# A change to a kernel

A Trainium2 kernel in raw Bass. Each change is traced through the code before it is run; then its result is given, and at the end why.

## The inputs

From the reference program:

~~~python
kernel_name = 'mk_gnn_resnorm_d4_gnn_r8_32de70'
~~~

The reference program's inputs, by name, type and shape:

~~~text
x: float32 [6250, 128]
src: int32 [206250]
dst: int32 [206250]
edge_type_32: int32 [206250]
edge_weight: float32 [206250]
edge_weight1: float32 [206250, 1]
L0_gnn_W_msg_1: float32 [128, 128]
L0_gnn_b_msg_1: float32 [128]
L0_gnn_W_msg_2: float32 [128, 128]
L0_gnn_b_msg_2: float32 [128]
L0_gnn_W_msg_3: float32 [128, 128]
L0_gnn_b_msg_3: float32 [128]
L0_gnn_W_att_1: float32 [256, 1]
L0_gnn_b_att_1: float32 [1]
L0_gnn_W_att_2: float32 [256, 1]
L0_gnn_b_att_2: float32 [1]
L0_gnn_W_att_3: float32 [256, 1]
L0_gnn_b_att_3: float32 [1]
L0_gnn_W_c1: float32 [256, 128]
L0_gnn_b_c1: float32 [128]
L0_gnn_W_c2: float32 [128, 128]
L0_gnn_b_c2: float32 [128]
L1_gnn_W_proj: float32 [128, 128]
L1_gnn_w_edge: float32 [256]
L1_gnn_ln_gamma: float32 [128]
L1_gnn_ln_beta: float32 [128]
L2_gnn_weight: float32 [8, 128, 128]
L2_gnn_w_comp: float32 [32, 8]
L2_gnn_loop_weight: float32 [128, 128]
L2_gnn_h_bias: float32 [128]
L3_gnn_W: float32 [128, 128]
L3_gnn_b: float32 [128]
L3_gnn_gamma: float32 [128]
L3_gnn_beta: float32 [128]
~~~

## The kernel

This version passes the check below. Parts that the changes do not touch are left out, as marked.

~~~python
from contextlib import ExitStack
import numpy as np
import concourse.bass as bass
from concourse import mybir
F32 = mybir.dt.float32
BF16 = mybir.dt.bfloat16
I32 = mybir.dt.int32
U16 = mybir.dt.uint16
U8 = mybir.dt.uint8
U32 = mybir.dt.uint32
ALU = mybir.AluOpType
ACT = mybir.ActivationFunctionType
AX = mybir.AxisListType
P = 128
# ... lines 15 to 17 left out
WIN = 32
# ... lines 19 to 21 left out
GRP = 4
# ... lines 23 to 27 left out
HALF = WIN // 2
# ... lines 29 to 44 left out
RELS, BASES = 32, 8
# ... lines 46 to 54 left out
def bcast_mid(ap, n):
    return ap.unsqueeze(1).to_broadcast([ap.shape[0], n, ap.shape[1]])
# ... lines 57 to 76 left out
def on(ins, sem, value):
    if not isinstance(value, int) or value > 0:
        ins.wait_op(sem, value, "sem-ge")
    return ins
# ... lines 81 to 98 left out
def scope(nc, ctx):
    def sb(name, shape, dt=F32):
        return ctx.enter_context(nc.sbuf_tensor(name, shape, dt))
    def ps(name, shape, dt=F32):
        return ctx.enter_context(nc.psum_tensor(name, shape, dt))
    def sem(name):
        return ctx.enter_context(nc.semaphore(name))
    return sb, ps, sem
# ... lines 107 to 109 left out
        def _(pool):
            pool.sem_clear(range(sh.first_sem, SEM_END))
def build_constants(nc, sh):
    with ExitStack() as ctx:
        sb, ps, sem = scope(nc, ctx)
        zeroed, ident_ok, iota_ok = sem("zeroed"), sem("ident_ok"), sem("iota_ok")
        placed = sem("placed")
        block = ctx.enter_context(nc.Block())
        @block.gpsimd
        def _(pool):
            build_identity(nc, pool, sh.ident, zeroed, ident_ok)
            pool.iota(sh.iota[:], pattern=[[1, WIN]], base=0, channel_multiplier=0,
                      allow_small_or_imprecise_dtypes=True)
            pool.memset(sh.ones[:], 1.0)
            pool.memset(sh.eps[:], LN_EPS)
            pool.memset(sh.zero[:], 0.0)
            pool.iota(sh.lane[:], pattern=[[1, 1]], base=0, channel_multiplier=1,
                      allow_small_or_imprecise_dtypes=True)
        @block.vector
        def _(v):
            v.memset(sh.place[:], 0.0).then_inc(placed, 1)
            v.wait_ge(placed, 1)
            v.wait_ge(ident_ok, 1)
            v.tensor_copy(sh.ident_bf[:], sh.ident[:])
            for k in range(4):
                for q in range(4):
                    rows = slice(WIN * k, WIN * k + WIN)
                    v.tensor_copy(sh.place[rows, q, WIN * q:WIN * q + WIN], sh.ident[rows, rows])
# ... lines 138 to 141 left out
def build_tiles_and_tables(nc, sh, w, packed, win_dram, slot_dram, need_dram, block_dram):
# ... lines 143 to 146 left out
    with ExitStack() as ctx:
        sb, ps, sem = scope(nc, ctx)
# ... lines 149 to 241 left out
        block = ctx.enter_context(nc.Block())
# ... lines 243 to 298 left out
        def _(pool):
# ... lines 300 to 325 left out
            for k in range(BCHUNKS):
                pool.indirect_dma_start(
                    out=edge_rows[:, k, :], out_offset=None,
                    in_=w["dst"].rearrange("(a b) -> a b", b=ROW),
                    in_offset=bass.IndirectOffsetOnAxis(ap=row_i[:, k:k + 1], axis=0),
# ... lines 331 to 334 left out
            for k in range(CHUNKS):
                pool.indirect_dma_start(
                    out=raw[:, k].rearrange("p a b -> p (a b)"), out_offset=None,
                    in_=packed.rearrange("t k e -> t (k e)"),
                    in_offset=bass.IndirectOffsetOnAxis(ap=tile_off[:, k:k + 1], axis=0),
# ... lines 340 to 476 left out
        def _(v):
# ... lines 478 to 486 left out
            def finish_batch(i):
# ... lines 488 to 490 left out
                v.tensor_tensor(biased, psC[:, 0:BN].rearrange("p (j f) -> p j f", f=D),
                                bcast_mid(b3_row, BT), ALU.add).then_inc(biased_ok, 1)
                at_least(v, stored[b], 16 * (i // 2))
                terms = psC[:, BN:BN + 6 * BT].rearrange("p (j s k) -> p j s k", s=2, k=3)
                then(v.tensor_tensor(src_part, terms[:, :, 0, :], bcast_mid(b_att, BT), ALU.add))
# ... lines 496 to 500 left out
            def convert(k):
# ... lines 502 to 505 left out
                then(v.tensor_scalar(clipped, rel, 0.0, float(HALF - 1), op0=ALU.max, op1=ALU.min))
                then(v.tensor_tensor(rel, rel, clipped, ALU.is_equal))
                then(v.scalar_tensor_tensor(out=inside, in0=rel, scalar=FAR, in1=clipped,
                                            op0=ALU.mult, op1=ALU.add))
                then(v.tensor_tensor(near, inside, bcast_last(lift[:, chunks], P), ALU.add))
                then(v.tensor_scalar(inside, inside, -FAR, None, op0=ALU.add))
# ... lines 512 to 535 left out
            for k in range(BCHUNKS):
                then(v.tensor_scalar(less, edge_rows[:, k, :], thr_col[:, k:k + 1], 0.0,
                                     op0=ALU.is_lt, op1=ALU.add, accum_out=partial[:, k:k + 1]))
            v.wait_ge(const, 2)
            then(v.scalar_tensor_tensor(out=bound[:, 0:BCHUNKS], in0=row_f, scalar=float(ROW),
                                        in1=partial, op0=ALU.mult, op1=ALU.add))
# ... lines 542 to 546 left out
            then(v.tensor_scalar(edge_i[:, 1, :], ps_next, float(P - 1), None, op0=ALU.add))
# ... lines 548 to 552 left out
            then(v.tensor_tensor(npair, npair, some, ALU.mult))
            v.sem_inc(npair_ok, 1)
            then(v.tensor_scalar(cut, cut, 0.0, None, op0=ALU.is_gt))
            v.tensor_tensor(per_block[:, :, 0], cut, some, ALU.mult)
# ... lines 557 to 568 left out
            then(v.scalar_tensor_tensor(out=tile_f, in0=spare, scalar=float(TCOLS), in1=tile_f,
                                        op0=ALU.mult, op1=ALU.add))
            then(v.tensor_scalar(tile_f, tile_f, float(TILES), None, op0=ALU.min))
            v.tensor_copy(tile_off, tile_f).then_inc(off_ok, 1)
            then(v.scalar_tensor_tensor(out=block_f, in0=spare, scalar=-float(BCHUNKS * P), in1=block_of,
                                        op0=ALU.mult, op1=ALU.add))
            then(v.tensor_copy(block_i, block_f))
            v.tensor_scalar(base, block_f, float(HALF), None, op0=ALU.mult)
            then(v.tensor_scalar(odd_i, block_i, 1, None, op0=ALU.bitwise_and))
            then(v.tensor_copy(odd, odd_i))
            v.tensor_scalar(lift, odd, float(HALF), -FAR, op0=ALU.mult, op1=ALU.add)
            then(v.tensor_tensor(win_f, block_f, odd, ALU.subtract))
            then(v.tensor_scalar(win_f, win_f, 0.5, None, op0=ALU.mult))
# ... lines 582 to 591 left out
            then(v.tensor_scalar(last_i, last_i, float(PERIOD - 1), None, op0=ALU.is_equal))
            then(v.scalar_tensor_tensor(out=last_i, in0=turn_i, scalar=1.0, in1=last_i,
                                        op0=ALU.add, op1=ALU.mult))
            then(v.tensor_scalar(slot_i, tile_t, RING - 1, None, op0=ALU.bitwise_and))
            then(v.tensor_tensor(slot_i, slot_i, last_i, ALU.add))
# ... lines 597 to 599 left out
            then(v.tensor_scalar(last_i, last_i, float(APART_AT), None, op0=ALU.is_equal))
            then(v.scalar_tensor_tensor(out=last_i, in0=turn_i, scalar=float(RING + 2 - APART_AT % RING),
                                        in1=last_i, op0=ALU.add, op1=ALU.mult))
            then(v.tensor_tensor(slot_i, slot_i, last_i, ALU.add))
# ... lines 604 to 606 left out
            v.tensor_scalar(need_t[:], need_i, 1.0, float(GATHERS), op0=ALU.add,
# ... lines 608 to 615 left out
            v.tensor_scalar(free_i, ps_t[0:1, 0:GATHERS], 3.0, None, op0=ALU.add).then_inc(free_ok, 1)
# ... lines 617 to 712 left out
def windows_of(eng, nc, sh, name, row=None):
    return Table(eng, nc, f"{name}_window", sh.win_all if row is None else row, WINDOWS - 1)
def slots_of(eng, nc, sh, name, row=None, ahead=False):
# ... lines 716 to 735 left out
def gather_rows(pool, sh, layer, table, rows, slot_free):
    for g in range(GATHERS):
        if g >= RING_GROUPS:
            pool.wait_ge(slot_free, g - RING_GROUPS + 1)
        for t in range(GRP * g, GRP * g + GRP):
            if gathered_on_pool(layer, t):
                pool.indirect_dma_start(
                    out=rows[:, slot_of(t), :], out_offset=None, in_=table[:, :],
                    in_offset=bass.IndirectOffsetOnAxis(ap=sh.src_all[:, t:t + 1], axis=0),
# ... lines 745 to 806 left out
def pace_gathers(sp, sh, layer, used, slot_free, rows_ready, helper, w, scalar_rows=None):
# ... lines 808 to 825 left out
def add_up(v, sh, windows, out, summed, added, i, m, rows=P, width=AROW):
    n = group(i, m)
    into = windows.of(m)
    done, before = plus(v, n, 1), plus(v, n, 0)
    for u, window in enumerate(into):
# ... lines 831 to 833 left out
        ins = v.tensor_tensor(to, to, out[0:rows, m % 2, u, 0:width], ALU.add)
        if u == 0:
            on(ins, summed, done)
        else:
            on(ins, added[u - 1], done)
        ins.then_inc(added[u], 1)
class RelRows:
# ... lines 841 to 843 left out
    def load(self, act, sh, hotT_ok, n, m):
        at_least(act, hotT_ok, n - 3)
        pairs = sh.rel_rows[bass.ds(n * GRP, GRP), :].rearrange("(a t) e -> a (t e)", a=1)
        act.dma_start(self.rows[:, m % 4, :], pairs.to_broadcast([WIN, GRP * P])).then_inc(self.landed[m % 4], 16)
# ... lines 848 to 850 left out
class Turned:
    def __init__(self, sb, name, v, sh, rel, z_mm, hotT_ok):
        self.buf = sb(f"{name}_hotT", [WIN, 2, GRP * P], BF16)
        self.sh, self.rel, self.z_mm, self.hotT_ok = sh, rel, z_mm, hotT_ok
    def make(self, v, i, m):
# ... lines 856 to 858 left out
        on(v.tensor_scalar(self.buf[:, m % 2, :], self.rel.rows[:, m % 4, :], self.sh.lane[0:WIN, 0:1], None,
                           op0=ALU.is_equal), self.z_mm, two_ago).then_inc(self.hotT_ok, 1)
def attention_edges(nc, sh, w):
    with ExitStack() as ctx:
        sb, ps, sem = scope(nc, ctx)
        rows = sb("rows0", [P, SLOTS, TROW])
        helper = RowByRow(sb, sem, "l0", sh.table, rows)
# ... lines 866 to 874 stand in the diff
        hotT_ok, z_mm, z_ready = sem("hotT_ok"), sem("z_mm"), sem("z_ready")
        relu_ok, a_ready, hot_ok = sem("relu_ok"), sem("a_ready"), sem("hot_ok")
# ... lines 877 to 881 left out
        block = ctx.enter_context(nc.Block())
        ACT_ZERO = WINDOWS // 3 * AROW
        @block.sync
        def _(sp):
            wide.load(sp, sh)
            pace_gathers(sp, sh, 0, summed, slot_free, rows_ready, helper, w)
        @block.gpsimd
        def _(pool):
            gather_rows(pool, sh, 0, sh.table, rows, slot_free)
        @block.scalar
        def _(act):
            def weights(n, m):
# ... lines 894 to 896 left out
                act.activation(zr[:, b], z[:, b], ACT.Relu).then_inc(relu_ok, 1)
                act.wait_ge(relu_ok, n + 1)
                at_least(act, s_ready, n - 1)
                act.activation(a[:, b], zr[:, b], ACT.Exp).then_inc(a_ready, 1)
            slots = slots_of(act, nc, sh, "l0act", wide.slot)
            needs = Needs(act, nc, "l0act_need", sh.need_all)
            def take_terms(i, m):
# ... lines 904 to 908 left out
                at_least(act, z_mm, n - 1)
                act.wait_ge(rows_ready, need)
# ... lines 911 to 916 stand in the diff
            take_terms(None, 0)
            take_terms(None, 1)
            act.copy(sh.acc[:, 0:ACT_ZERO],
                     sh.zero[:, 0:1].to_broadcast([P, ACT_ZERO])).then_inc(zeroed, 1)
            weights(0, 0)
            @each_group(act)
            def _(i, m):
                n = group(i, m)
                weights(n + 1, m + 1)
                take_terms(i, m + 2)
                rel.load(act, sh, hotT_ok, n + 4, m + 4)
# ... lines 928 to 949 left out
            def _(i, m):
                terms(i, m + 1)
                n, b = group(i, m), m % 2
                found = slots.of(m, overtaken=True)
                pe.wait_ge(s_ready, n + 1)
                at_least(pe, added[GRP - 1], n - 1)
                for u, slot in enumerate(found):
                    mm = pe.matmul(out[:, b, u, 0:AROW], S[:, b, u].rearrange("p k d -> p (k d)"),
                                   flat[:, bass.ds(slot * TROW, AROW)], start=True, stop=True)
                mm.then_inc(summed, 1)
        @block.vector
        def _(v):
            windows = windows_of(v, nc, sh, "l0", wide.win)
            v.wait_ge(wide.landed, 32)
            def hot(i, m):
# ... lines 965 to 971 stand in the diff
                now = plus(v, n, 1)
                at_least(v, relu_ok, plus(v, n, -1))
                on(v.tensor_reduce(z[:, b], zps[:, b, 0:9 * GRP].rearrange("p (u s k) -> p u k s", s=3, k=3),
                                   axis=AX.X, op=ALU.add), z_mm, now).then_inc(z_ready, 1)
            def weigh(i, m):
# ... lines 977 to 979 left out
                on(v.tensor_tensor(S[:, b, :, 0:3, :],
                                   S[:, b, :, 3:4, :].to_broadcast([P, GRP, 3, WIN]),
                                   a[:, b].unsqueeze(3).to_broadcast([P, GRP, 3, WIN]),
# ... lines 983 to 988 stand in the diff
            scores(None, 0)
            weigh(None, 0)
            @each_group(v)
            def _(i, m):
                hot(i, m + 1)
                scores(i, m + 1)
                turned.make(v, i, m + 2)
                if not (i is None and m == 0):
                    add_up(v, sh, windows, out, summed, added, i, m - 1)
                if m % 4 == 0:
                    windows.load(i, m)
                weigh(i, m + 1)
            add_up(v, sh, windows, out, summed, added, None, GROUPS - 1)
class Chain:
    def __init__(self, eng, sem, turn=0, per_turn=0, base=0):
        self.eng, self.sem, self.start, self.per_turn = eng, sem, turn * per_turn + base, per_turn
# ... lines 1005 to 1012 left out
class Norm:
# ... lines 1014 to 1030 left out
    def apply(self, v, chain, y, turn):
        v.wait_ge(self.std_ok, turn + 1)
        chain.then(v.reciprocal(self.rstd[:], self.std[:]))
        for j in range(BT):
            ins = v.tensor_scalar(y[:, j, :], y[:, j, :], self.mean_var[:, j, 0:1],
                                  self.rstd[:, j:j + 1], op0=ALU.subtract, op1=ALU.mult)
# ... lines 1037 to 1050 left out
def set_zero(pool, sh, cols):
    return pool.tensor_copy(cols, sh.zero[0:cols.shape[0], 0:1].to_broadcast(list(cols.shape)))
def finish_attention(nc, sh, w):
    with ExitStack() as ctx:
        sb, ps, sem = scope(nc, ctx)
# ... lines 1056 to 1067 left out
        psA, psB, psC, psD = (ps(f"ps1{c}", [P, 1024]) for c in "ABCD")
# ... lines 1069 to 1077 left out
        block = ctx.enter_context(nc.Block())
# ... lines 1079 to 1091 left out
            def _(i, more):
                if more:
                    sp.wait_ge(x_T, i + 1)
                    sp.dma_start(x_rows, batch_rows(sh.xpad, i + 1)).then_inc(x_in, 16)
                sp.wait_ge(x1_ok, i + 1)
                sp.dma_start(batch_rows(sh.x1, i), y).then_inc(x1_out, 16)
            sp.wait_ge(x1_out, 16 * BATCHES)
        @block.gpsimd
        def _(pool):
            pool.wait_ge(inv_ok, 1)
            @each_batch(pool)
            def _(i):
                pool.wait_ge(norm_ok, i + 1)
                set_zero(pool, sh, sh.acc[0:2 * WIN, bass.ds(i * BW * AROW, BW * AROW)]).then_inc(cleared, 1)
                pool.wait_ge(cleared, i + 1)
# ... lines 1107 to 1164 left out
        def _(act):
            act.wait_ge(params, PARAMS)
            def first_part(i):
                act.wait_ge(hn, i + 1)
                act.copy(hnT[:], psB[:, 0:BN]).then_inc(hn_sb, 1)
# ... lines 1170 to 1173 left out
            def _(i, more):
                norm.scalar(act, sh, i)
                if more:
                    first_part(i + 1)
                act.wait_ge(h_mm, i + 1)
                at_least(act, stored, 16 * i)
                act.copy(table[:, :, 0:D], tiles_of(psB[:, 0:BN])).then_inc(feat_ok, 1)
                act.wait_ge(feat_ok, i + 1)
                act.wait_ge(terms_ok, i + 1)
                act.dma_start(batch_rows(sh.table1, i), table[:]).then_inc(stored, 16)
            act.wait_ge(stored, 16 * BATCHES)
        @block.vector
        def _(v):
# ... lines 1187 to 1195 left out
            once.then(v.scalar_tensor_tensor(out=inv[0:3 * WIN, :], in0=inv[0:3 * WIN, :],
                                             scalar=1.0 / 3.0, in1=inv_deg[0:3 * WIN, :],
                                             op0=ALU.mult, op1=ALU.mult))
# ... lines 1199 to 1202 left out
            def normalise_sums(i):
                at_least(v, hn, i)
                v.tensor_tensor(normed[:], window_slice(sh.acc, i * BW, AROW, BW)[0:3 * WIN, :, 0:D],
                                bcast_last(inv[0:3 * WIN, bass.ds(i * BW, BW)], D),
                                ALU.mult).then_inc(norm_ok, 1)
# ... lines 1208 to 1215 left out
            def _(i, more):
# ... lines 1217 to 1220 left out
                chain.then(v.tensor_tensor(y, tiles_of(psD[:, 0:BN]), bcast_mid(b_c2[:], BT), ALU.add))
# ... lines 1222 to 1248 left out
def softmax_edges(nc, sh, w):
    with ExitStack() as ctx:
        sb, ps, sem = scope(nc, ctx)
        rows = sb("rows1", [P, SLOTS, TROW])
# ... lines 1253 to 1259 stand in the diff
        leaky = sb("leaky1", [P, 2, GRP])
        a = sb("a1", [P, 2, GRP])
        w_all = sb("w_all1", [P, TCOLS])
# ... lines 1263 to 1268 stand in the diff
        w_in, top_ok, top_all, shift_link = sem("w_in"), sem("top_ok"), sem("top_all"), sem("shift_link")
        hotT_ok, z_mm, z_ok = sem("hotT_ok"), sem("z_mm"), sem("z_ok")
# ... lines 1271 to 1276 left out
        block = ctx.enter_context(nc.Block())
        @block.sync
        def _(sp):
            sp.dma_start(w_all[:], sh.w_dram).then_inc(w_in, 16)
            wide.load(sp, sh)
            pace_gathers(sp, sh, 1, summed, slot_free, rows_ready, helper, w)
            sp.wait_ge(w_in, 16)
        @block.gpsimd
        def _(pool):
            pool.wait_ge(top_ok, 1)
            pool.partition_all_reduce(top_both[:], top[:], P, bass.bass_isa.ReduceOp.max
                                      ).then_inc(top_all, 1)
            gather_rows(pool, sh, 1, sh.table1, rows, slot_free)
        @block.scalar
        def _(act):
# ... lines 1292 to 1299 left out
            def take_terms(i, m):
# ... lines 1301 to 1305 left out
                at_least(act, z_mm, n - 1)
                act.wait_ge(rows_ready, need)
# ... lines 1308 to 1313 stand in the diff
            take_terms(None, 0)
            take_terms(None, 1)
            weights(0, 0)
            @each_group(act)
            def _(i, m):
                n = group(i, m)
                weights(n + 1, m + 1)
                take_terms(i, m + 2)
                rel.load(act, sh, hotT_ok, n + 4, m + 4)
# ... lines 1323 to 1344 left out
            def _(i, m):
                terms(i, m + 1)
                n, b = group(i, m), m % 2
                found = slots.of(m, overtaken=True)
                pe.wait_ge(s_ready, n + 1)
                pe.wait_ge(ws_ok, n + 1)
                at_least(pe, added[GRP - 1], n - 1)
                for u, slot in enumerate(found):
                    mm = pe.matmul(out[0:2 * WIN, b, u, 0:AROW], S[:, b, u].rearrange("p k d -> p (k d)"),
                                   flat[:, bass.ds(slot * TROW, AROW)], start=True, stop=True)
                mm.then_inc(summed, 1)
        @block.vector
        def _(v):
            windows = windows_of(v, nc, sh, "l1", wide.win)
            v.wait_ge(wide.landed, 32)
            def scores(i, m):
# ... lines 1361 to 1364 left out
                v.tensor_reduce(pairs, zps[:, b, 0:3 * GRP].rearrange("p (u s) -> p u s", s=3),
                                axis=AX.X, op=ALU.add).then_inc(z_ok, 1)
            def leak(i, m):
# ... lines 1368 to 1371 left out
                on(v.scalar_tensor_tensor(out=leaky[:, b], in0=pairs, scalar=SLOPE, in1=pairs,
                                          op0=ALU.mult, op1=ALU.max), z_ok, now).then_inc(z_ready, 1)
            def hot(i, m):
                n, b = group(i, m), m % 2
# ... lines 1376 to 1382 stand in the diff
                                   ALU.mult), hot_ok, now).then_inc(ws_ok, 1)
            def weigh(i, m):
                n, b = group(i, m), m % 2
                now = plus(v, n, 1)
                on(v.tensor_tensor(S[:, b, :, 0, :], one_hots[:, b], bcast_last(a[:, b], WIN), ALU.mult),
                   a_ready, now).then_inc(s_ready, 1)
            v.tensor_reduce(top[:], sh.terms1[:].rearrange("p c k -> p k c"), axis=AX.X,
# ... lines 1390 to 1392 left out
            once.then(v.tensor_tensor(top[:, 0:1], top_both[:, 0:1], top_both[:, 1:2], ALU.add))
            once.then(v.scalar_tensor_tensor(out=top[:, 1:2], in0=top[:, 0:1], scalar=SLOPE,
                                             in1=top[:, 0:1], op0=ALU.mult, op1=ALU.max))
            once.then(v.tensor_scalar(sh.minus_shift[:], top[:, 1:2], -1.0, SHIFT_MARGIN,
                                      op0=ALU.mult, op1=ALU.add))
# ... lines 1398 to 1403 stand in the diff
            weigh(None, 0)
            @each_group(v)
            def _(i, m):
                scores(i, m + 1)
                hot(i, m + 1)
                leak(i, m + 1)
                turned.make(v, i, m + 2)
                if not (i is None and m == 0):
                    add_up(v, sh, windows, out, summed, added, i, m - 1, 2 * WIN)
                if m % 4 == 0:
                    windows.load(i, m)
                weigh(i, m + 1)
            add_up(v, sh, windows, out, summed, added, None, GROUPS - 1, 2 * WIN)
            last = Chain(v, far_link)
            last.then(v.tensor_scalar(far[:], sh.rel_all[:, 0:PAIRS], 0.0, NO_EDGE,
                                      op0=ALU.is_lt, op1=ALU.mult))
            last.then(v.tensor_tensor(far[:], far[:], z_all[:, 0:PAIRS], ALU.add))
            v.tensor_reduce(sh.best[:], far[:], axis=AX.X, op=ALU.max)
# ... lines 1422 to 1430 left out
def finish_softmax(nc, sh, w):
    with ExitStack() as ctx:
        sb, ps, sem = scope(nc, ctx)
# ... lines 1434 to 1441 left out
        deg = ps("deg2", [P, NODE_TILES])
# ... lines 1443 to 1451 left out
        block = ctx.enter_context(nc.Block())
# ... lines 1453 to 1471 left out
        def _(pool):
            pool.partition_all_reduce(best_all[:], sh.best[:], P, bass.bass_isa.ReduceOp.max
                                      ).then_inc(best_ok, 1)
        @block.tensor
        def _(pe):
            for q in range(4):
                col = sh.acc[WIN:2 * WIN, :].rearrange("p (c q f) -> p c q f", q=4, f=AROW)[:, :, q, D]
                mm = pe.matmul(deg[:], sh.place[WIN:2 * WIN, q, :], col, start=q == 0, stop=q == 3)
            mm.then_inc(deg_mm, 1)
        @block.scalar
        def _(act):
# ... lines 1483 to 1494 left out
            def clear(k):
                cols = slice(k * BW * AROW, (k + 1) * BW * AROW)
                act.copy(sh.acc[:, cols], sh.zero[:, 0:1].to_broadcast([P, BW * AROW])).then_inc(cleared, 1)
# ... lines 1498 to 1516 left out
        def _(v):
            once = Chain(v, small_link)
            v.wait_ge(best_ok, 1)
            v.scalar_tensor_tensor(out=score[:], in0=best_all[:], scalar=SLOPE, in1=best_all[:],
                                   op0=ALU.mult, op1=ALU.max).then_inc(score_ok, 1)
            v.wait_ge(small_ok, 1)
            once.then(v.tensor_scalar(small[:], small[:], 1e-6, None, op0=ALU.mult))
# ... lines 1524 to 1534 left out
            def divide_and_add(i):
                rows = rows_of(i)
                v.wait_ge(piece_in[piece_of[i]], GATHERED)
                chain.then(v.tensor_scalar(den[:, rows], sums[:, rows, D], small[:, 0:1], None, op0=ALU.add))
                chain.then(v.reciprocal(inv[:, rows], den[:, rows]))
                for c in range(BT * i, BT * i + BT):
                    ins = v.scalar_tensor_tensor(out=sums[:, c, 0:D], in0=sums[:, c, 0:D],
                                                 scalar=inv[:, c:c + 1], in1=x_all[:, c, :],
                                                 op0=ALU.mult, op1=ALU.add)
# ... lines 1544 to 1548 left out
            def prepare(i):
                rows = rows_of(i)
                invert_root(0, i)
                v.scalar_tensor_tensor(out=away[:, rows], in0=moments[0][:, rows, 0], scalar=-1.0,
                                       in1=std[0][:, rows], op0=ALU.mult, op1=ALU.mult).then_inc(root_ok, 1)
            def scale_and_shift(i):
                y = sums[:, rows_of(i), 0:D]
                v.wait_ge(normed, i + 1)
                chain.then(v.tensor_tensor(y, y, bcast_mid(gamma[:], BT), ALU.mult))
                v.tensor_tensor(y, y, bcast_mid(beta[:], BT), ALU.add).then_inc(shifted, 1)
            def add_input(i):
                rows = rows_of(i)
                v.wait_ge(gelu_ok, i + 1)
                chain.then(v.tensor_tensor(x_all[:, rows, :], sums[:, rows, 0:D], x_all[:, rows, :], ALU.add))
                moments_of(1, i, x_all[:, rows, :])
            def normalise(i):
                invert_root(1, i)
                for c in range(BT * i, BT * i + BT):
                    ins = v.tensor_scalar(x_all[:, c, :], x_all[:, c, :], moments[1][:, c, 0:1],
                                          std[1][:, c:c + 1], op0=ALU.subtract, op1=ALU.mult)
# ... lines 1569 to 1583 left out
def relation_edges(nc, sh, w):
    with ExitStack() as ctx:
        sb, ps, sem = scope(nc, ctx)
        rows, still = sb("rows2", [P, SLOTS, D]), sb("still2", [P, 2, GRP, D])
        helper = RowByRow(sb, sem, "l2", sh.x2, rows)
        one_hot = sb("one_hot2", [P, GRP, HALF])
        S = sb("S2", [P, 2, GRP, BASES, HALF])
        types, type_hot = sb("types2", [GRP * RELS, 4, P]), sb("type_hot", [GRP * RELS, 2, P], BF16)
# ... lines 1592 to 1604 stand in the diff
        type_ok, coef_mm, coef_ok, s_ready = sem("type_ok"), sem("coef_mm"), sem("coef_ok"), sem("s_ready")
        based, T_ok, summed, hot_ok = (sem(n) for n in ("based", "T_ok", "summed", "hot_ok"))
        plain_ok, split_ok, parts_ok = sem("plain_ok"), sem("split_ok"), sem("parts_ok")
        added = [sem(f"added{u}") for u in range(GRP)]
        block = ctx.enter_context(nc.Block())
        PARAMS = (2 + GRP) * 16
        assert GRP * RELS == P
        def load_types(act, n, j):
            at_least(act, type_ok, n - 3)
            pair_types = sh.type_rows[bass.ds(n * GRP, GRP), :]
            act.dma_start(types[:, j % 4, :],
                          pair_types.unsqueeze(1).to_broadcast([GRP, RELS, P])).then_inc(types_in[j % 4], 16)
        @block.sync
        def _(sp):
            sp.dma_start(w_base[:], w["L2_gnn_weight"].rearrange("b d f -> d b f")).then_inc(params, 16)
            sp.wait_ge(comp_zero, 1)
            for u in range(GRP):
                sp.dma_start(comp[RELS * u:RELS * u + RELS, BASES * u:BASES * u + BASES],
                             w["L2_gnn_w_comp"]).then_inc(params, 16)
            sp.dma_start(n_all[:], sh.n_dram).then_inc(params, 16)
            pace_gathers(sp, sh, 2, taken, slot_free, rows_ready, helper, w)
            sp.wait_ge(params, PARAMS)
        @block.gpsimd
        def _(pool):
            for u in range(GRP):
                at_least(pool, rel_ok, u)
                pool.iota(rel_id[RELS * u:RELS * u + RELS, :], pattern=[[1, 1]], base=0,
                          channel_multiplier=1, allow_small_or_imprecise_dtypes=True).then_inc(rel_ok, 1)
            gather_rows(pool, sh, 2, sh.x2, rows, slot_free)
        @block.scalar
        def _(act):
            slots, needs = slots_of(act, nc, sh, "l2"), Needs(act, nc, "l2_need", sh.need_all)
            flat = rows[:].rearrange("p r c -> p (r c)")
            def take_rows(i, m):
# ... lines 1639 to 1643 left out
                act.wait_ge(rows_ready, need)
                at_least(act, based, n - 1)
# ... lines 1646 to 1651 stand in the diff
            take_rows(None, 1)
            @each_group(act, EVEN_FIRST)
            def _(i, m):
                n = group(i, m)
                act.wait_ge(based, n + 1)
                if m % 2 == 0 and not (i is None and m < 4):
                    act.wait_ge(summed, halves(i, m) - 1)
                for u in range(GRP):
                    ins = act.copy(T[:, m // 2 % 2, :, m % 2, u, :],
                                   per_base[:, m % 2, u, :].rearrange("p (b d) -> p b d", d=HALF))
                ins.then_inc(T_ok, 1)
                load_types(act, n + 4, m)
                take_rows(i, m + 2)
# ... lines 1665 to 1667 left out
        def _(pe):
            def coefficients(n, b):
                pe.wait_ge(type_ok, n + 1)
                at_least(pe, coef_ok, n)
                pe.matmul(coef_ps[:], type_hot[:, b, :], comp_parts[:].rearrange("p s k -> p (s k)"), start=True,
                          stop=True).then_inc(coef_mm, 1)
            def over_bases(n, b):
                pe.wait_ge(T_ok, n + 1)
                at_least(pe, added[GRP - 1], n - 3)
                for k in range(BASES):
                    mm = pe.matmul(summed_ps[:, b, 0:2 * GRP * HALF], w_base[:, k, :],
                                   T[:, b, k].rearrange("p g u d -> p (g u d)"),
                                   start=k == 0, stop=k == BASES - 1)
# ... lines 1681 to 1699 left out
        def _(v):
            blocks = Table(v, nc, "l2_block", sh.block_all, BLOCKS - 1)
            def type_one_hot(i, m):
                two_ago = plus(v, group(i, m), -1)
                v.wait_ge(types_in[m % 4], fours(i, m) * 16 + 16)
                on(v.tensor_scalar(type_hot[:, m % 2], types[:, m % 4, :], rel_id[:, 0:1], None,
                                   op0=ALU.is_equal), coef_mm, two_ago).then_inc(type_ok, 1)
            def add_blocks(i, m):
# ... lines 1708 to 1711 left out
                for u, window in enumerate(into):
                    to = window_slice(sh.acc, window, HALF)
                    if u == 0:
                        at_least(v, added[GRP - 1], before)
                    at = HALF * (GRP * (m % 2) + u)
                    ins = v.tensor_tensor(to, to, summed_ps[:, m // 2 % 2, at:at + HALF], ALU.add)
                    if u == 0:
                        on(ins, summed, done)
                    else:
                        on(ins, added[u - 1], last)
                    ins.then_inc(added[u], 1)
            def weigh(i, m):
                n, b = group(i, m), m % 2
# ... lines 1725 to 1745 stand in the diff
            v.sem_inc(parts_ok, 1)
            type_one_hot(None, 0)
            @each_group(v, EVEN_FIRST)
            def _(i, m):
                weigh(i, m)
                type_one_hot(i, m + 1)
                if not (i is None and m < 4):
                    add_blocks(i, m - 4)
                if m % 4 == 3:
                    blocks.load(i, m - 3)
# ... lines 1756 to 1759 left out
def finish_relations(nc, sh, w):
    with ExitStack() as ctx:
        sb, ps, sem = scope(nc, ctx)
# ... lines 1763 to 1769 left out
        psA, psB, psC, psD = (ps(f"ps3{c}", [P, 1024]) for c in "ABCD")
# ... lines 1771 to 1777 left out
        block = ctx.enter_context(nc.Block())
        @block.sync
        def _(sp):
            rows = sh.x2.rearrange("(c p) f -> p c f", p=P)
            sp.dma_start(x_all[:, 0:BT, :], rows[:, 0:BT, :]).then_inc(first_in, 16)
            sp.dma_start(w_loop[:], w["L2_gnn_loop_weight"]).then_inc(params, 16)
            sp.dma_start(w3[:], w["L3_gnn_W"]).then_inc(params, 16)
            sp.dma_start(bias[:], row_of(w["L2_gnn_h_bias"])).then_inc(params, 16)
            sp.dma_start(x_all[:, BT:NODE_TILES, :], rows[:, BT:NODE_TILES, :]).then_inc(rest_in, 16)
            @each_batch(sp)
            def _(i):
                sp.wait_ge(x3_kept, i + 1)
                sp.dma_start(batch_rows(sh.x3, i), x_all[:, bass.ds(i * BT, BT), :]).then_inc(x3_out, 16)
            sp.wait_ge(x3_out, 16 * BATCHES)
# ... lines 1792 to 1806 left out
            def _(i, more):
                if more:
                    set_apart(i + 1)
                clear(i)
                pool.wait_ge(x3_ok, i + 1)
                pool.tensor_copy(x_all[:, bass.ds(i * BT, BT), :], y).then_inc(x3_kept, 1)
# ... lines 1813 to 1845 left out
        def _(act):
            act.wait_ge(deg_ok, 1)
            act.activation(root[:], deg[:], ACT.Sqrt).then_inc(root_ok, 1)
            def copy_sums(i):
                at_least(act, mixed, i)
                act.copy(sums[:], sh.acc[:, bass.ds(i * BN, BN)]).then_inc(sums_ok, 1)
# ... lines 1852 to 1854 left out
            def _(i, more):
# ... lines 1856 to 1860 left out
                act.copy(x3T[:], psC[:, 0:BN]).then_inc(x3T_sb, 1)
# ... lines 1862 to 1871 left out
        def _(v):
            once = Chain(v, setup)
            once.then(v.tensor_scalar(deg[:], sh.weight_sum[:], 1.0, None, op0=ALU.add))
# ... lines 1875 to 1878 left out
            v.tensor_tensor(sh.dinv[:], root[:], above[:], ALU.mult).then_inc(dinv_ok, 1)
# ... lines 1880 to 1887 left out
            def _(i, more):
# ... lines 1889 to 1893 left out
                chain.then(v.tensor_tensor(y, tiles_of(psB[:, 0:BN]), bcast_mid(bias[:], BT), ALU.add))
# ... lines 1895 to 1897 left out
                chain.then(v.scalar_tensor_tensor(out=y, in0=y, scalar=0.0, in1=x_rows,
                                                  op0=ALU.max, op1=ALU.add))
# ... lines 1900 to 1905 left out
def convolution_edges(nc, sh, w):
    with ExitStack() as ctx:
        sb, ps, sem = scope(nc, ctx)
        rows = sb("rows3", [P, SLOTS, D])
# ... lines 1910 to 1919 stand in the diff
        added = [sem(f"added{u}") for u in range(GRP)]
        block = ctx.enter_context(nc.Block())
        @block.sync
        def _(sp):
            sp.dma_start(w_all[:], sh.w_dram).then_inc(w_in, 16)
            pace_gathers(sp, sh, 3, summed, slot_free, rows_ready, helper, w, scalar_rows)
            sp.wait_ge(w_in, 16)
        @block.gpsimd
        def _(pool):
            gather_rows(pool, sh, 3, sh.table3, rows, slot_free)
# ... lines 1930 to 1935 stand in the diff
            @each_group(pe)
            def _(i, m):
# ... lines 1938 to 1948 left out
                mm.then_inc(summed, 1)
        @block.vector
# ... lines 1951 to 1962 stand in the diff
            weigh(None, 0)
            @each_group(v)
            def _(i, m):
                weigh(i, m + 1)
                if not (i is None and m == 0):
                    add_up(v, sh, windows, out, summed, added, i, m - 1, WIN, D)
                if m % 4 == 0:
                    windows.load(i, m)
            add_up(v, sh, windows, out, summed, added, None, GROUPS - 1, WIN, D)
def finish_convolution(nc, sh, w, result):
    with ExitStack() as ctx:
        sb, ps, sem = scope(nc, ctx)
# ... lines 1975 to 1981 left out
        total = ps("total4", [P, 2, 512])
# ... lines 1983 to 1987 left out
        block = ctx.enter_context(nc.Block())
# ... lines 1989 to 1999 left out
            def _(i, more):
                sp.wait_ge(done, i + 1)
                if more:
                    sp.dma_start(batch_rows(result, i), y[:, bass.ds(i * BT, BT), :]).then_inc(stored, 16)
# ... lines 2004 to 2008 left out
        def _(pool):
            pool.affine_select(out=real[:], in_=sh.ones[:, 0:1], compare_op=ALU.is_gt, fill=0.0,
                               base=N - FULL * P, pattern=[[0, 1]], channel_multiplier=-1
                               ).then_inc(real_ok, 1)
        @block.tensor
        def _(pe):
            for k, (of, ready) in enumerate(((y, y_ok), (own, squared))):
                @staggered(pe)
                def _(i, more):
                    pe.wait_ge(ready, i + 1)
                    for j in range(BT):
                        row = of[:, bass.ds(i * BT + j, 1), :].rearrange("p a f -> p (a f)")
                        mm = pe.matmul(total[:, k, 0:D], sh.ones[:], row,
                                       start=isinstance(i, int) and i + j == 0,
                                       stop=not more and j == BT - 1)
                    mm.then_inc(total_ok, 1)
        @block.scalar
        def _(act):
            @each_batch(act)
            def _(i):
                rows = bass.ds(i * BT, BT)
                act.wait_ge(centred, i + 1)
                act.activation(own[:, rows, :], y[:, rows, :], ACT.Square).then_inc(squared, 1)
            act.wait_ge(var_in, 1)
            act.activation(scale[:], scale[:], ACT.Sqrt, bias=sh.eps[:, 0:1]).then_inc(root_ok, 1)
            @each_batch(act)
            def _(i):
                norm.scalar(act, sh, i)
        @block.vector
        def _(v):
            def mask_padding(chain, i):
                if isinstance(i, int) and i > 0:
                    chain.then(v.tensor_scalar(y[:, FULL, :], y[:, FULL, :], real[:, 0:1], None,
                                               op0=ALU.mult))
# ... lines 2043 to 2045 left out
            def _(i, more):
                chain = Chain(v, link1, i, 3)
                rows = bass.ds(i * BT, BT)
                v.wait_ge(first_in if isinstance(i, int) and i == 0 else rest_in, GATHERED)
                chain.then(v.tensor_tensor(y[:, rows, :], y[:, rows, :], own[:, rows, :], ALU.add))
                chain.then(v.tensor_tensor(y[:, rows, :], y[:, rows, :],
                                           bcast_last(sh.dinv[:, rows], D), ALU.mult))
                chain.then(v.tensor_tensor(y[:, rows, :], y[:, rows, :], bcast_mid(bias[:], BT), ALU.add))
                chain.close()
                mask_padding(chain, i)
                v.sem_inc(y_ok, 1)
            once = Chain(v, link2)
            v.wait_ge(total_ok, BATCHES)
            once.then(v.tensor_scalar(mean[:], total[:, 0, 0:D], 1.0 / N, None, op0=ALU.mult))
            @staggered(v)
            def _(i, more):
                chain = Chain(v, link3, i, 1)
                rows = bass.ds(i * BT, BT)
                chain.then(v.tensor_tensor(y[:, rows, :], y[:, rows, :], bcast_mid(mean[:], BT),
                                           ALU.subtract))
                chain.close()
                mask_padding(chain, i)
                v.sem_inc(centred, 1)
            v.wait_ge(total_ok, 2 * BATCHES)
            v.tensor_scalar(scale[:], total[:, 1, 0:D], 1.0 / N, None, op0=ALU.mult).then_inc(var_in, 1)
            v.wait_ge(root_ok, 1)
            once.then(v.reciprocal(scale[:], scale[:]))
            once.then(v.tensor_tensor(scale[:], scale[:], gamma[:], ALU.mult))
            v.wait_ge(x_in, 16)
            @each_batch(v)
            def _(i):
                chain = Chain(v, link4, i, 3 + NORM_LINKS)
                rows = y[:, bass.ds(i * BT, BT), :]
                chain.then(v.tensor_tensor(rows, rows, bcast_mid(scale[:], BT), ALU.mult))
                chain.then(v.tensor_tensor(rows, rows, bcast_mid(beta[:], BT), ALU.add))
                chain.then(v.scalar_tensor_tensor(out=rows, in0=rows, scalar=0.0,
                                                  in1=x3[:, bass.ds(i * BT, BT), :],
                                                  op0=ALU.max, op1=ALU.add))
                norm.vector(v, chain, rows, i)
                v.sem_inc(done, 1)
                chain.close()
def build(nc, w, result):
    def dram(name, shape, dt=F32):
        return nc.dram_tensor(name, shape, dt, kind="Internal").ap()
    with ExitStack() as ctx:
        sb, _, _ = scope(nc, ctx)
        sh = Shared()
        _, _, sem = scope(nc, ctx)
        sh.rows_in = sem("rows_in")
        sh.fetched = [sem(f"fetched{k}") for k in range(CHUNKS)]
        sh.gathered = [sem(f"gathered{q}") for q in range(RING_GROUPS)]
        sh.first_sem = sh.gathered[-1].num + 1
        sh.win_all, sh.slot_all = sb("win_all", [1, TCOLS], U8), sb("slot_all", [1, TCOLS], U8)
        sh.need_all, sh.free_all = sb("need_all", [1, TCOLS // GRP], U16), sb("free_all", [1, 408], I32)
        sh.block_all = sb("block_all", [1, TCOLS], U16)
        sh.ident_bf = sb("ident_bf", [P, P], BF16)
        sh.ident, sh.iota, sh.ones = sb("ident", [P, P]), sb("iota", [P, WIN]), sb("ones", [P, P])
        sh.eps, sh.place = sb("eps", [P, 1]), sb("place", [P, 4, P])
        sh.zero = sb("zero", [P, 1])
        sh.src_all, sh.rel_all = sb("src_all", [P, TILES], I32), sb("rel_all", [P, TCOLS], BF16)
        sh.rel_half = sb("rel_half", [P, TCOLS], BF16)
        sh.lane = sb("lane", [P, 1])
        sh.minus_shift, sh.best = sb("minus_shift", [P, 1]), sb("best_edge", [P, 1])
        sh.weight_sum, sh.dinv = sb("weight_sum", [P, NODE_TILES]), sb("dinv", [P, NODE_TILES])
        sh.acc = sb("acc", [P, WINDOWS * AROW])
        sh.xpad, sh.x1, sh.x2, sh.x3 = (dram(n, (NPAD, D)) for n in ("xpad", "x1", "x2", "x3"))
        sh.table, sh.table1 = dram("table0", (NPAD, TROW)), dram("table1_rows", (NPAD, TROW))
        sh.table3 = dram("table3_rows", (NPAD, D))
# ... lines 2114 to 2116 left out
        sh.win_wide, sh.slot_wide = dram("win_wide", (TCOLS,), I32), dram("slot_wide", (TCOLS,), I32)
        sh.type_rows, sh.rel_rows = dram("types_tiled", (TCOLS, P)), dram("rel_tiled", (TCOLS, P), BF16)
        sh.w_dram, sh.n_dram = dram("weights_tiled", (P, TCOLS)), dram("norms_tiled", (P, TCOLS))
# ... lines 2120 to 2153 left out
~~~

## The check

Each version is built for the chip and then run in the instruction-level simulator with its race detector on. The run must end, and the outputs must be finite and agree with the reference within bounds. A version can fail by a data race, a semaphore race, a deadlock, NaN or inf, wrong values, a read of memory that it has not written, or a refusal by the build. The simulator fills memory that was never written with NaN and refuses most reads of bytes that still belong to an earlier tile.

## Change 1, to the kernel above

~~~diff
--- before.py
+++ after.py
@@ -866,9 +866,13 @@
         flat = rows[:].rearrange("p r c -> p (r c)")
         flat_bf = flat.bitcast(BF16)
         S = sb("S0", [P, 2, GRP, 4, WIN])
-        z, zr, a = (sb(name, [P, 2, GRP, 3]) for name in ("z0", "zr0", "a0"))
+        z, zr = (sb(name, [P, 2, GRP, 3]) for name in ("z0", "zr0"))
         out = ps("out0", [P, 2, GRP, 256])
         zps = ps("zps0", [P, 2, 512])
+        beside = ps("beside0", [P, 512])
+        lanes = beside[:, 0:WIN]
+        a = beside[:, WIN:WIN + 6 * GRP].rearrange("p (b u k) -> p b u k", b=2, k=3)
+        lanes_ok = sem("lanes_ok")
         terms_of = sb("terms_of0", [P, 2, GRP, 9], BF16)
         taken = sem("taken")
         slot_free, rows_ready = sem("slot_free"), sem("rows_ready")
@@ -911,6 +915,7 @@
                 for u, slot in enumerate(found):
                     ins = act.copy(terms_of[:, b, u, :], flat_bf[:, bass.ds(slot * (2 * TROW) + 2 * (D + 1), 9)])
                 ins.then_inc(taken, 1)
+            act.copy(lanes, sh.iota[:]).then_inc(lanes_ok, 1)
             for n in range(4):
                 rel.load(act, sh, hotT_ok, n, n)
             act.wait_ge(wide.landed, 32)
@@ -965,7 +970,7 @@
                 n, b = group(i, m), m % 2
                 two_ago = plus(v, n, -1)
                 on(v.tensor_tensor(S[:, b, :, 3, :], bcast_last(sh.rel_all[:, bass.ds(n * GRP, GRP)], WIN),
-                                   bcast_mid(sh.iota[:], GRP), ALU.is_equal),
+                                   bcast_mid(lanes, GRP), ALU.is_equal),
                    summed, two_ago).then_inc(hot_ok, 1)
             def scores(i, m):
                 n, b = group(i, m), m % 2
@@ -983,6 +988,7 @@
                                    ALU.mult), a_ready, now).then_inc(s_ready, 1)
             for m in range(2):
                 turned.make(v, None, m)
+            v.wait_ge(lanes_ok, 1)
             hot(None, 0)
             v.memset(sh.acc[:, ACT_ZERO:], 0.0).then_inc(zeroed, 1)
             v.wait_ge(zeroed, 2)
@@ -1253,7 +1259,6 @@
         helper = RowByRow(sb, sem, "l1", sh.table1, rows)
         flat = rows[:].rearrange("p r c -> p (r c)")
         flat_bf = flat.bitcast(BF16)
-        one_hots = sb("one_hot1", [P, 2, GRP, WIN])
         S = sb("S1", [P, 2, GRP, 2, WIN])
         z_all = sb("z_all1", [P, TCOLS])
         far = sb("far1", [P, PAIRS])
@@ -1263,6 +1268,10 @@
         top, top_both = sb("top1", [P, 2]), sb("top_both", [P, 2])
         out = ps("out1", [P, 2, GRP, 256])
         zps = ps("zps1", [P, 2, 512])
+        beside = ps("beside1", [P, 512])
+        lanes = beside[:, 0:WIN]
+        one_hots = beside[:, WIN:WIN + 2 * GRP * WIN].rearrange("p (b u d) -> p b u d", b=2, d=WIN)
+        lanes_ok = sem("lanes_ok")
         terms_of = sb("terms_of1", [P, 2, GRP, 3], BF16)
         taken = sem("taken")
         slot_free, rows_ready = sem("slot_free"), sem("rows_ready")
@@ -1308,6 +1317,7 @@
                 for u, slot in enumerate(found):
                     ins = act.copy(terms_of[:, b, u, :], flat_bf[:, bass.ds(slot * (2 * TROW) + 2 * (D + 1), 3)])
                 ins.then_inc(taken, 1)
+            act.copy(lanes, sh.iota[:]).then_inc(lanes_ok, 1)
             for n in range(4):
                 rel.load(act, sh, hotT_ok, n, n)
             act.wait_ge(wide.landed, 32)
@@ -1376,7 +1386,7 @@
                 now, two_ago = plus(v, n, 1), plus(v, n, -1)
                 tiles = bass.ds(n * GRP, GRP)
                 on(v.tensor_tensor(one_hots[:, b], bcast_last(sh.rel_all[:, tiles], WIN),
-                                   bcast_mid(sh.iota[:], GRP), ALU.is_equal),
+                                   bcast_mid(lanes, GRP), ALU.is_equal),
                    s_ready, two_ago).then_inc(hot_ok, 1)
                 at_least(v, summed, two_ago)
                 on(v.tensor_tensor(S[:, b, :, 1, :], one_hots[:, b], bcast_last(w_all[:, tiles], WIN),
@@ -1398,6 +1408,7 @@
             for m in range(2):
                 turned.make(v, None, m)
             v.wait_ge(w_in, 16)
+            v.wait_ge(lanes_ok, 1)
             scores(None, 0)
             hot(None, 0)
             leak(None, 0)
@@ -1592,13 +1603,16 @@
         rel_id = sb("rel_id", [GRP * RELS, 1])
         comp = sb("comp", [GRP * RELS, GRP * BASES])
         comp_parts = sb("comp_parts", [GRP * RELS, 3, GRP * BASES], BF16)
-        coef, plain = sb("coef", [P, GRP, BASES]), sb("plain", [P, GRP * BASES])
         T = sb("T2", [P, 2, BASES, 2, GRP, HALF])
         w_base = sb("w_base", [P, BASES, D])
         n_all = sb("n_all2", [P, TCOLS])
         per_base = ps("per_base", [P, 2, GRP, BASES * HALF])
         coef_ps = ps("coef_ps", [P, 3 * GRP * BASES])
         summed_ps = ps("summed_ps", [P, 2, 512])
+        beside = ps("beside2", [P, 512])
+        lanes, plain = beside[:, 0:HALF], beside[:, HALF:HALF + GRP * BASES]
+        coef = beside[:, HALF + GRP * BASES:HALF + 2 * GRP * BASES].rearrange("p (u k) -> p u k", k=BASES)
+        lanes_ok = sem("lanes_ok")
         params, rel_ok, comp_zero = sem("params"), sem("rel_ok"), sem("comp_zero")
         slot_free, rows_ready, taken = sem("slot_free"), sem("rows_ready"), sem("taken")
         types_in = [sem(f"types_in{s}") for s in range(4)]
@@ -1646,6 +1660,7 @@
                 for u, slot in enumerate(found):
                     ins = act.copy(still[:, b, u, :], flat[:, bass.ds(slot * D, D)])
                 ins.then_inc(taken, 1)
+            act.copy(lanes, sh.iota[:, 0:HALF]).then_inc(lanes_ok, 1)
             for n in range(4):
                 load_types(act, n, n)
             take_rows(None, 0)
@@ -1725,21 +1740,22 @@
                 tiles = bass.ds(n * GRP, GRP)
                 now, before, two_ago = (plus(v, n, k) for k in (1, 0, -1))
                 on(v.tensor_tensor(one_hot[:], bcast_last(sh.rel_half[:, tiles], HALF),
-                                   bcast_mid(sh.iota[:, 0:HALF], GRP), ALU.is_equal),
+                                   bcast_mid(lanes, GRP), ALU.is_equal),
                    s_ready, before).then_inc(hot_ok, 1)
-                on(v.tensor_reduce(plain[:], coef_ps[:].rearrange("p (s k) -> p k s", s=3), axis=AX.X, op=ALU.add),
+                on(v.tensor_reduce(plain, coef_ps[:].rearrange("p (s k) -> p k s", s=3), axis=AX.X, op=ALU.add),
                    coef_mm, now).then_inc(plain_ok, 1)
                 at_least(v, s_ready, before)
-                on(v.tensor_tensor(coef[:], plain[:].rearrange("p (u k) -> p u k", k=BASES),
+                on(v.tensor_tensor(coef, plain.rearrange("p (u k) -> p u k", k=BASES),
                                    bcast_last(n_all[:, tiles], BASES), ALU.mult),
                    plain_ok, now).then_inc(coef_ok, 1)
                 at_least(v, based, two_ago)
                 v.wait_ge(hot_ok, now)
                 on(v.tensor_tensor(S[:, b], one_hot[:].unsqueeze(2).to_broadcast([P, GRP, BASES, HALF]),
-                                   coef[:].unsqueeze(3).to_broadcast([P, GRP, BASES, HALF]), ALU.mult),
+                                   coef.unsqueeze(3).to_broadcast([P, GRP, BASES, HALF]), ALU.mult),
                    coef_ok, now).then_inc(s_ready, 1)
             v.memset(comp[:], 0.0).then_inc(comp_zero, 1)
             v.wait_ge(rel_ok, GRP)
+            v.wait_ge(lanes_ok, 1)
             v.wait_ge(params, PARAMS)
             split = Chain(v, split_ok)
             split_in_three(v, split.then, comp[:], comp_parts[:])
@@ -1910,10 +1926,13 @@
         helper = RowByRow(sb, sem, "l3", sh.table3, rows)
         scalar_rows = ScalarRows(sb, sem, "l3", sh.table3, rows)
         flat = rows[:].rearrange("p r c -> p (r c)")
-        one_hot = sb("one_hot3", [P, 2, GRP, WIN])
         S = sb("S3", [P, 2, GRP, WIN])
         w_all = sb("w_all3", [P, TCOLS])
         out = ps("out3", [P, 2, GRP, 256])
+        beside = ps("beside3", [P, 512])
+        lanes = beside[:, 0:WIN]
+        one_hot = beside[:, WIN:WIN + 2 * GRP * WIN].rearrange("p (b u d) -> p b u d", b=2, d=WIN)
+        lanes_ok = sem("lanes_ok")
         slot_free, rows_ready, w_in = sem("slot_free"), sem("rows_ready"), sem("w_in")
         link, s_ready = sem("link"), sem("s_ready")
         summed = sem("summed")
@@ -1930,6 +1949,9 @@
         @block.scalar
         def _(act):
             scalar_rows.fetch(act, w, slot_free)
+        @block.scalar
+        def _(act):
+            act.copy(lanes, sh.iota[:]).then_inc(lanes_ok, 1)
         @block.tensor
         def _(pe):
             slots, needs = slots_of(pe, nc, sh, "l3"), Needs(pe, nc, "l3_need", sh.need_all)
@@ -1951,12 +1973,13 @@
         def _(v):
             windows = windows_of(v, nc, sh, "l3")
             v.wait_ge(w_in, 16)
+            v.wait_ge(lanes_ok, 1)
             def weigh(i, m):
                 n, b = group(i, m), m % 2
                 now, two_ago = plus(v, n, 1), plus(v, n, -1)
                 tiles = bass.ds(n * GRP, GRP)
                 on(v.tensor_tensor(one_hot[:, b], bcast_last(sh.rel_all[:, tiles], WIN),
-                                   bcast_mid(sh.iota[:], GRP), ALU.is_equal),
+                                   bcast_mid(lanes, GRP), ALU.is_equal),
                    summed, two_ago).then_inc(link, 1)
                 on(v.tensor_tensor(S[:, b], one_hot[:, b], bcast_last(w_all[:, tiles], WIN), ALU.mult),
                    link, now).then_inc(s_ready, 1)
~~~

### Trace

1. The diff, in order.
 - Attention: `a` moves from SBUF to a new PSUM tensor `beside0` [128, 512] fp32, together with `lanes` (32 columns). A semaphore `lanes_ok` is added.
 - Attention ScalarE: `act.copy(lanes, sh.iota[:])` ahead of the first `rel.load`.
 - Attention VectorE: `hot` reads `lanes`, with `v.wait_ge(lanes_ok, 1)` before `hot(None, 0)`.
 - Softmax: `one_hots` moves to `beside1` next to `lanes`, with the same ScalarE copy and VectorE wait.
 - Relations: `coef`, `plain` and `lanes` (16 columns) go to `beside2`, with the same copy and wait.
 - Convolution: `one_hot` and `lanes` go to `beside3`. A second `@block.scalar` function holding the copy follows the one that calls `scalar_rows.fetch`. VectorE waits `lanes_ok` before `weigh`.

2. PSUM space. `out0` is 2·4·256·4 = 8192 bytes, which is 4 banks. `zps0` is 2 banks and `beside0` is 1, so the printed total is 7 of 8. Softmax is the same. Relations print `per_base` with 2 banks, `coef_ps` with 384 bytes (at most a bank), `summed_ps` with 2 and `beside2` with 1, so 6. Convolution prints 4 + 1. Columns used are 32+24 = 56, 32+256 = 288, 16+64 = 80 and 288, all within 512. Lines 877 to 881 and their like are left out; the printed tensors fit.

3. Operand legality. Every new PSUM write is fp32, and the writers are ScalarE and VectorE, which may write PSUM. The Trainium skill's PSUM page allows a VectorE instruction one tensor input from PSUM. Attention `hot` takes `rel_all` (SBUF) and `lanes` (PSUM). `weigh` takes S (SBUF) and `a` (PSUM). Softmax `hot` has one PSUM input, and so do both products of `one_hots` with `w_all` and with `a1`. Relations: `plain` reduces `coef_ps` alone, `coef` takes `plain` and SBUF `n_all`, and S takes SBUF `one_hot` and PSUM `coef`. Convolution `weigh` takes one PSUM input each time. No GpSimd or DMA line printed touches these tensors.

4. Attention bank sharing: can ScalarE's Exp write `a` while VectorE reads `lanes` or `a` in the same bank? The same skill page says that two engines on one bank and quadrant collide even at disjoint columns, so the order must cover the whole bank. For group n, VectorE runs `hot(n)`, `scores(n)` (which increments `z_ready`), `turned.make`, `add_up`, then `weigh(n)`, which waits `a_ready` at n+1. ScalarE's `weights(n)` consumes z of group n through Relu, so its Exp follows `scores(n)`. The lines holding its z wait (894 to 896) are left out, but a read of z needs it.

5. First trips for that pair. `hot(0)` reads lanes, `scores(0)` raises `z_ready` to 1, Exp(0) raises `a_ready` to 1, and `weigh(0)` reads `a`. Then come `hot(1)`, `scores(1)` with `z_ready` 2, Exp(1), `weigh(1)`. For n = 50, `weigh(49)` and `hot(50)` stand before `scores(50)` in VectorE's strict FIFO, and Exp(50) comes after it. Between `scores(50)` and `weigh(50)`, VectorE's `turned.make` works in SBUF and `add_up` reads `out`, which lies in other banks. The last group keeps the same form. `weigh` reads `a` only after `a_ready`, so the alternation holds.

6. Attention start-up. The copy of `lanes` stands in ScalarE's stream before `rel.load` for groups 0 to 3. `turned.make` on VectorE needs those loads, and the `lanes_ok` wait comes after it. The copy's source `sh.iota` is written in the constants block. No cycle appears, and `lanes_ok` has one increment and one waiter.

7. Softmax. ScalarE touches `beside1` only for the `lanes` copy, completed before `v.wait_ge(lanes_ok, 1)` passes; `hot(None, 0)` comes later. Afterwards only VectorE uses the bank. `hot` into `one_hots[:, b]` still waits `s_ready` two groups back, and its reader waits `hot_ok`. The copy again precedes `rel.load`, so nothing waits in a ring.

8. Relations. The copy stands before `load_types` and `take_rows(None, 0)`, with no printed wait ahead of it inside that function. VectorE waits `lanes_ok` before the first `weigh`. `plain` and `coef` are written and read by VectorE alone, guarded by `plain_ok`, `coef_ok` and `s_ready` as printed. PE reads S and `comp_parts`, not `coef`.

9. Convolution: when does ScalarE run the copy? The printed ScalarE code is:
 `def _(act): scalar_rows.fetch(act, w, slot_free)`
 followed by a second function on the same engine with `act.copy(lanes, sh.iota[:]).then_inc(lanes_ok, 1)`. One engine has one in-order instruction stream, so functions taken in the order of registration place the copy behind the whole of `fetch`.

10. What does `fetch` need? Its body is left out, but it receives `slot_free`, the semaphore that `gather_rows` waits with `pool.wait_ge(slot_free, g - RING_GROUPS + 1)` once `g >= RING_GROUPS`. It fills row slots of the same ring `rows3` for layer 3, so its later rows need freed slots.

11. Who raises `slot_free`? `pace_gathers(sp, sh, 3, summed, slot_free, rows_ready, helper, w, scalar_rows)` receives `summed` as the used count. `summed` comes from PE's `mm.then_inc(summed, 1)`, and PE's product uses S, which VectorE makes in `weigh` with `s_ready`. VectorE's first `weigh(None, 0)` stands after `v.wait_ge(lanes_ok, 1)`.

12. By hand: `lanes_ok` = 0, so VectorE holds and `s_ready` stays 0. PE makes no product, `summed` stays 0, and SP frees no slots. ScalarE's `fetch` fills the first ring's share and then waits for `slot_free` to reach 1, which never comes. The copy behind it never issues, so `lanes_ok` stays 0. The ring closes: ScalarE, VectorE, PE, SP, ScalarE.

13. Could another handling of the second function save it? If it replaced the first, `fetch` would vanish, and rows that `scalar_rows` is to supply to the pacing would never land, which also stalls. If the copy ran first there would be no ring, but the printed order puts it last. The other three layers differ precisely here: their copy stands before any slot-dependent work on ScalarE.

14. Weighing. The PSUM sharing in attention is the riskiest race and closes through `z_ready` and `a_ready`. The stall in convolution does not depend on the schedule, resting only on `fetch` waiting `slot_free`, as its argument indicates. A build refusal of a repeated engine function is a lesser possibility. The forecast is a deadlock in the convolution layer.

Verdict before the run: it deadlocks (chance of passing: 7 in 100).

### Result

The version deadlocked.

~~~text
DeadlockException: Deadlock detected!
simulate(): machine quiescent with 9 timeline(s) still parked — deadlock:
  Core 0: SP waits for PE, PE waits for DVE, DVE waits for ACT, ACT waits for SP.
  The program has branches, so an instruction said to be still to come may never run.
  Core 0: SP is stuck at I-104903 (EventSemaphore, just before kernel.py:798): summed (Sem214) is 0 and must be >= 1. PE I-157360 (Matmult, kernel.py:1969) would add 1, but comes 15 instructions after I-157318, where PE is stuck; 12 more instructions would add to it.
  Core 0: PE is stuck at I-157318 (EventSemaphore, just before kernel.py:1969): s_ready (Sem215) is 0 and must be >= 1. DVE I-158054 (TensorTensor, kernel.py:1984) would add 1, but comes 1 instruction after I-158053, where DVE is stuck; 13 more instructions would add to it.
  Core 0: DVE is stuck at I-158053 (TensorTensor, kernel.py:1981): lanes_ok (Sem220) is 0 and must be >= 1. ACT I-157306 (TensorCopy, kernel.py:1954) would add 1, but comes 6074 instructions after I-136488, where ACT is stuck.
  Core 0: ACT is stuck at I-136488 (TensorLoad, kernel.py:764): slot_free (Sem219) is 0 and must be >= 8. SP I-104903 (EventSemaphore, just before kernel.py:798) would add 1, but SP is stuck at it; 394 more instructions would add to it.
  Core 0: PL is stuck at I-130570 (RegisterMove, just
~~~

## Trying a fix

Steps 9 to 12 found this ring. DVE lacks `lanes_ok` 1; ACT's copy comes 6074 instructions behind its `slot_free` wait for 8, while SP and PE miss `summed` and `s_ready`. The copy must precede `scalar_rows.fetch`; the other three layers already place theirs early enough.

~~~diff
--- before.py
+++ after.py
@@ -1949,8 +1949,6 @@
         @block.scalar
         def _(act):
+            act.copy(lanes, sh.iota[:]).then_inc(lanes_ok, 1)
             scalar_rows.fetch(act, w, slot_free)
-        @block.scalar
-        def _(act):
-            act.copy(lanes, sh.iota[:]).then_inc(lanes_ok, 1)
         @block.tensor
         def _(pe):
~~~

The copy now heads ScalarE's stream in the convolution block and needs only `sh.iota`, so `lanes_ok` reaches 1 before any slot wait. VectorE, PE and SP can then advance and free slots for `fetch`. Counts and PSUM space stay as they were. What remains is a fault hidden until now, in the left-out lines or in the final values; the printed order of accesses to `beside3` makes that unlikely. Chance of passing: 93 in 100.

The patched version passed the check.

The run confirms that the ring is gone and that all four layers complete within the bounds in the simulator; the patched version was not run on a chip. The patch cures the fault: it only moves the copy ahead of `fetch`, adds no wait and keeps every part of the change. It gives up only that `fetch` could be issued before the copy. The other three layers' copies need no mending.

## Why change 1 failed

The rule, from the code and the message: an increment must not stand in one engine's stream behind a wait that depends on it. In the passing kernel before the change, no `lanes_ok` existed and VectorE read `sh.iota` directly, so nothing on VectorE waited for a copy queued behind `fetch`.

A chip would hang too (not run): each engine has its own instruction stream, and the Trainium skill's page on hangs lists unsatisfiable semaphore waits as a cause.

The trace in hindsight. Steps 9 to 12 decided it, and the cause was the right one. Step 12 is false in one number: "waits for `slot_free` to reach 1" should read 8, as ACT's line in the message states.

Steps 10 and 12 rested on the body of `fetch`, which is left out, inferring its wait from the `slot_free` argument; the message settles that. Step 9's assumption that functions follow registration order, and step 13's doubt about replacement, are settled by the copy's reported place behind the stuck wait. Steps 4 to 6 also leaned on left-out lines, for the z wait and for the wait of `turned.make` on the loads. The patched version passes, which supports steps 2 to 8 for the simulator only.

To carry over. When a new producer is appended to an engine's stream, check which waits stand ahead of it there, and whether any of them depends on the consumer that waits for that producer.
